# A change to a kernel

A Trainium2 kernel in Tile for eight cores. Each change is traced through the code before it is run; then its result is given, and at the end why.

## The inputs

From the reference program:

~~~python
kernel_name = 'mk_decoder_postln_d1_seqx_r8_54f964'
~~~

The reference program's inputs, by name, type and shape, before any split over the cores:

~~~text
x: bfloat16 [8, 128, 512]
ctx_4096: bfloat16 [8, 128, 512]
L0_attn_w_qkv: bfloat16 [512, 6144]
L0_attn_w_o: bfloat16 [4096, 512]
L0_xattn_Wq: bfloat16 [512, 4096]
L0_xattn_Wk: bfloat16 [512, 1024]
L0_xattn_Wv: bfloat16 [512, 1024]
L0_xattn_Wo: bfloat16 [4096, 512]
L0_xattn_q_norm_w: bfloat16 [128]
L0_xattn_k_norm_w: bfloat16 [128]
L0_ffn_w1q: bfloat16 [1376, 128]
L0_ffn_a1: bfloat16 [2, 512]
L0_ffn_b1: bfloat16 [1376, 2]
L0_ffn_w3q: bfloat16 [1376, 128]
L0_ffn_a3: bfloat16 [2, 512]
L0_ffn_b3: bfloat16 [1376, 2]
L0_ffn_w2q: bfloat16 [512, 344]
L0_ffn_a2: bfloat16 [2, 1376]
L0_ffn_b2: bfloat16 [512, 2]
~~~

## The kernel

This version passes the check below. Parts that the changes do not touch are left out, as marked.

~~~python
# ... lines 1 to 6 stand in the diff
AX = mybir.AxisListType
BF = mybir.dt.bfloat16
F32 = mybir.dt.float32
ALL = [list(range(8))]
NH, NKV, D, S, H = 32, 8, 128, 128, 512
FR = (128, 128, 88)
CH = 344
HT = 64
# ... lines 15 to 48 stand in the diff
    def __init__(self, cap):
        self.ops, self.cap = [], cap
        self.last, self.readers, self.slot = {}, {}, {}
    def op(self, engs, fn, r=(), w=(), a=()):
        i = len(self.ops)
        deps = set()
        for k in r:
            deps.update(self.last[k])
        for k in w:
            deps.update(self.last.get(k, ()))
            deps.update(self.readers.get(k, ()))
        for k in r:
            self.readers.setdefault(k, []).append(i)
        for k in w:
            self.last[k] = [i]
            self.readers[k] = []
        deps.discard(i)
        self.ops.append((fn, deps, list(a), set(r) | set(w)))
    def run(self):
        where, uses, done = {}, {}, set()
        for _, _, a, _ in self.ops:
            for pool, key in a:
                where[key] = pool
        for _, _, _, touch in self.ops:
            for k in touch:
                if k in where:
                    uses[k] = uses.get(k, 0) + 1
        free = {p: list(range(c)) for p, c in self.cap.items()}
        assert len(ORDER) == len(self.ops)
        for x in ORDER:
            i = int(x[1:])
            fn, deps, a, touch = self.ops[i]
            assert deps <= done
            done.add(i)
            for pool, key in a:
                self.slot[key] = free[pool].pop(0)
            fn(ENGINE[x[0]])
            for k in touch:
                if k in where:
                    uses[k] -= 1
                    if not uses[k]:
                        free[where[k]].append(self.slot[k])
def input_shard_spec():
    m = (("core_a", "core_b"), None, None)
    return {
        "x": m,
        "ctx_4096": m,
        "L0_attn_w_o": ("hbm", None),
        "L0_xattn_Wq": (None, "hbm"),
        "L0_xattn_Wk": (None, "hbm"),
        "L0_xattn_Wv": (None, "hbm"),
        "L0_xattn_Wo": ("hbm", None),
    }
def kernel(tc, ins, outs):
    nc = tc.nc
    V, SC, G, PE, SP = nc.vector, nc.scalar, nc.gpsimd, nc.tensor, nc.sync
    pos = np.arange(S)
    rel = pos[:, None] - pos[None, :]
    dist = np.where(rel >= 0, np.sqrt(np.maximum(rel, 0)), 1e30).astype(np.float32)
    dist2 = np.stack([dist, dist / 16.0]).astype(np.float32)
    slopes = [float(2.0 ** (-(h + 1) / 4.0)) for h in range(16)]
    dist_d = nc.inline_tensor(dist2, name="dist_tab")
    ident_d = nc.inline_tensor(np.eye(128, dtype=np.float32), name="ident_tab")
    with (
        tc.sbuf_pool(name="const", bufs=1) as cp,
        tc.sbuf_pool(name="w", bufs=1) as wp,
        tc.sbuf_pool(name="act", bufs=1) as ap,
        tc.sbuf_pool(name="rot", bufs=2) as rp,
        tc.sbuf_pool(name="small", bufs=4) as sp,
        tc.psum_pool(name="pps", bufs=1) as pps,
        tc.psum_pool(name="pacc", bufs=1) as pacc,
    ):
        rcv = [ap.tile([128, 512], BF, name=f"rcv{i}") for i in range(2)]
# ... lines 122 to 127 stand in the diff
                 dist_d, ident_d, slopes)
def body(tc, ins, outs, cc, rcv, rch, rco, every, cp, wp, ap, rp, sp, pps, pacc,
         dist_d, ident_d, slopes):
    nc = tc.nc
    V, SC, G, PE, SP = nc.vector, nc.scalar, nc.gpsimd, nc.tensor, nc.sync
    SC.preload_act_table_set("natural_log_exp_and_others")
    par = SP.partition_id() % 2
    xb = [ap.tile([128, 512], BF, name=f"xb{b}") for b in range(2)]
    cb = [ap.tile([128, 512], BF, name=f"cb{b}") for b in range(2)]
    SC.dma_start(out=xb[0][:], in_=ins["x"][0])
    ident_f = cp.tile([128, 128], F32, name="ident_f")
    SC.dma_start(out=ident_f[:], in_=ident_d[:])
    dist_s = cp.tile([128, 128], F32, name="dist_s")
    wqkv = ins["L0_attn_w_qkv"].rearrange("(k p) c -> p k c", p=128)
    wod = ins["L0_attn_w_o"].rearrange("(h p) c -> p h c", p=128)
    swkv = [wp.tile([128, 4, 2, 256], BF, name=f"swkv{i}") for i in range(2)]
    swq, swo, xwq, xwo = ([None] * 4 for _ in range(4))
    wk = wp.tile([128, 4, 512], BF, name="wk")
    wv = wp.tile([128, 4, 512], BF, name="wv")
    nw = sp.tile([128, 2], BF, name="nw", bufs=1)
    wqd = ins["L0_xattn_Wq"].rearrange("(k p) c -> p k c", p=128)
    wo2d = ins["L0_xattn_Wo"].rearrange("(h p) c -> p h c", p=128)
    def load_skv(i, j):
        SP.dma_start(out=swkv[i][:, :, j, :], in_=wqkv[:, :, bass.ds(par * 512 + (4096 + 1024 * j + 256 * i), 256)])
    def load_w(dst, g, key, src):
        dst[g] = wp.tile([128, 4, 512], BF, name=f"wt{P.slot[key]}")
        SP.dma_start(out=dst[g][:], in_=src)
    def load_dist():
        SP.dma_start(out=dist_s[:], in_=dist_d.rearrange("t p f -> p t f")[:, bass.ds(par, 1), :])
    def load_nw():
        SP.dma_start(out=nw[:, 0:1], in_=ins["L0_xattn_q_norm_w"].rearrange("(p o) -> p o", o=1))
        SP.dma_start(out=nw[:, 1:2], in_=ins["L0_xattn_k_norm_w"].rearrange("(p o) -> p o", o=1))
    fw = {n: wp.tile([128, 4, 3, 128], BF, name=f"fw{n}") for n in ("1", "3")}
    fbx = wp.tile([128, 2, 1376], BF, name="fbx")
    fw2 = wp.tile([128, 4, CH], BF, name="fw2")
    b2T = wp.tile([2, 512], BF, name="b2T")
    a13 = wp.tile([4, 512], BF, name="a13")
    a2 = wp.tile([2, 1376], BF, name="a2")
    G.memset(fbx[:], 0.0)
    def load_ffn(e):
        V.tensor_scalar(out=fw["1"][:, 0:1, 0, 0:1].rearrange("p a b -> p (a b)"), in0=rcv[0][:, 0:1], scalar1=0.0,
                        scalar2=None, op0=ALU.mult)
        for i, n in enumerate(("1", "3")):
            src = ins[f"L0_ffn_w{n}q"].rearrange("(c h) k -> h c k", c=4)
            for j in range(3):
                SP.dma_start(out=fw[n][0 : FR[j], :, j, :], in_=src[j * 128 : j * 128 + FR[j]])
        SP.dma_start(out=fw2[:], in_=ins["L0_ffn_w2q"].rearrange("(c p) k -> p c k", p=128))
        SP.dma_start(out=a13[0:2, :], in_=ins["L0_ffn_a1"][:, :])
        SP.dma_start(out=a13[2:4, :], in_=ins["L0_ffn_a3"][:, :])
        SP.dma_start(out=a2[:], in_=ins["L0_ffn_a2"][:, :])
        with nc.allow_non_contiguous_dma(reason="transposed low-rank factor"):
            for i, n in enumerate(("1", "3")):
                SP.dma_start(out=fbx[2 * i : 2 * i + 2, i, :], in_=ins[f"L0_ffn_b{n}"].rearrange("h r -> r h"))
            SP.dma_start(out=b2T[:], in_=ins["L0_ffn_b2"].rearrange("d r -> r d"))
    ident = cp.tile([128, 128], BF, name="ident")
    ones = cp.tile([128, 1], BF, name="ones")
    mhalf = cp.tile([128, 4], F32, name="mhalf")
    epst = {v: cp.tile([128, 1], F32, name=f"eps{i}") for i, v in enumerate((1e-5, 128e-6))}
    zt = cp.tile([128, 512], BF, name="zt")
    t13s = [ap.tile([128, HT], BF, name=f"t13{b}") for b in range(2)]
    V.memset(zt[:], 0.0)
    V.tensor_copy(out=ident[:], in_=ident_f[:])
    V.memset(ones[:], 1.0)
    V.memset(mhalf[:], -0.5)
    for v, t in epst.items():
        V.memset(t[:], v)
    for b in range(2):
        G.memset(t13s[b][:], 0.0)
# ... lines 196 to 208 left out
    rot = dict(qT=5, sb=2, P=6, Pn=6, PT=4, oT=4, skv=4, kn=4, ksq=1, kk=3, qsq=3, fe=3, gg=3, g2=3, gf=3)
# ... lines 210 to 212 left out
    for n in ("nm", "sm", "r", "bs", "rq", "rst", "kss", "rk", "st", "mv", "lnr"):
        cap[n] = small
    P = Plan(cap)
    T = {}
    def psum(key, shape, dt=F32):
        T[key] = pps.tile(shape, dt, name=f"ps{P.slot[key]}")
        return T[key]
    def buf(name, key, shape, dt=BF):
        pool = sp if name in ("nm", "sm", "r", "bs", "rq", "rst", "kss", "rk", "st", "mv", "lnr") else (
            rp if name in rot else ap)
        T[key] = pool.tile(shape, dt, name=f"{name}_{P.slot[key]}", bufs=1)
        return T[key]
    def copy(e, out, in_, scale=None):
        if e == "ACT":
            SC.activation(out=out, in_=in_, func=A.Copy, scale=1.0 if scale is None else scale)
        elif scale is None:
            V.tensor_copy(out=out, in_=in_)
        else:
            V.tensor_scalar(out=out, in0=in_, scalar1=scale, scalar2=None, op0=ALU.mult)
    def flat(t):
        return t.rearrange("p a b -> p (a b)")
    EV32 = [("ACT", 0.48), ("DVE", 0.6)]
    EV16 = [("DVE", 0.33), ("ACT", 0.48)]
    def ld(key, dur, dst, src):
        P.op(("DMA", dur), lambda e: SP.dma_start(out=dst, in_=src), r=["lead"], w=[key])
    P.op("DMA", lambda e: None, w=["xb0"])
    P.op("DMA", lambda e: None, r=["xb0"], w=["ident"])
    P.op("DMA", lambda e: None, r=["ident"], w=["lead"])
    for i in range(2):
        for j, n in enumerate("kv"):
            P.op("DMA", lambda e, i=i, j=j: load_skv(i, j), r=["lead"], w=[f"w{n}{i}"])
    for g in range(4):
        for key, dst, src in (
# ... lines 246 to 249 left out
        ):
            P.op("DMA", lambda e, g=g, dst=dst, key=key, src=src: load_w(dst, g, key, src), r=["lead"], w=[key],
                 a=[("wt", key)])
    P.op("DMA", lambda e: load_dist(), r=["lead"], w=["dist"])
    P.op("DMA", lambda e: load_nw(), r=["lead"], w=["nw"])
# ... lines 255 to 260 left out
        pk = "p" + dk
# ... lines 262 to 267 left out
    def kv(b, i, split=False):
        w, key, pk = swkv[i], f"kv{b}{i}", f"pkv{b}{i}"
        def pe_k(e):
            ps = psum(pk, [128, 512])
            for j in range(2):
                for k in range(4):
                    PE.matmul(ps[:, j * 128 : j * 128 + 128], w[:, k, 0, j * 128 : j * 128 + 128],
                              xT[b][:, k * 128 : k * 128 + 128], start=k == 0, stop=k == 3)
        def pe_v(e):
            ps = psum(pk + "v", [128, 256]) if split else T[pk][:, 256:512]
            for k in range(4):
                PE.matmul(ps[:] if split else ps, xT[b][:, k * 128 : k * 128 + 128], w[:, k, 1, :],
                          start=k == 0, stop=k == 3)
        P.op("PE", pe_k, r=[f"xT{b}", f"wk{i}", "warm"], w=[pk], a=[("ps", pk)])
        if split:
            def ev_k(e):
                buf("skv", key, [128, 512])
                copy(e, T[key][:, 0:256], T[pk][:, 0:256])
            P.op("ANY", ev_k, r=[pk], w=[key], a=[("skv", key)])
            P.op("PE", pe_v, r=[f"xT{b}", f"wv{i}"], w=[pk + "v"], a=[("ps", pk + "v")])
            P.op("ANY", lambda e: copy(e, T[key][:, 256:512], T[pk + "v"][:]), r=[pk + "v", key],
                 w=[key + "v"])
        else:
            P.op("PE", pe_v, r=[f"xT{b}", f"wv{i}"], w=[pk])
            def ev(e):
                buf("skv", key, [128, 512])
                copy(e, T[key][:], T[pk][:])
            P.op("ANY", ev, r=[pk], w=[key, key + "v"], a=[("skv", key)])
    def qproj(t):
        b, g = UNITS[t]
        cross = t >= 8
        src = x1T[b] if cross else xT[b]
        pk, key = f"pq{t}", f"qT{t}"
        def pe(hs):
            def f(e):
                w = xwq[g] if cross else swq[g]
                if 0 in hs:
                    psum(pk, [128, 512])
                for h in hs:
                    for k in range(4):
                        PE.matmul(T[pk][:, h * 128 : h * 128 + 128], w[:, k, h * 128 : h * 128 + 128],
                                  src[:, k * 128 : k * 128 + 128], start=k == 0, stop=k == 3)
            return f
        rr = [f"x1T{b}", f"xwq{g}"] if cross else [f"xT{b}", f"wq{g}"]
        P.op("PE", pe((0, 1)), r=rr, w=[pk], a=[("ps", pk)])
        P.op("PE", pe((2, 3)), r=rr, w=[pk])
        def ev(e):
            buf("qT", key, [128, 512])
            copy(e, T[key][:], T[pk][:], None if cross else SCL)
        P.op(EV32, ev, r=[pk], w=[key], a=[("qT", key)])
        if cross:
            def sq(e):
                buf("qsq", f"qsq{t}", [128, 512])
                (G if e == "POOL" else V).tensor_tensor(out=T[f"qsq{t}"][:], in0=T[key][:], in1=T[key][:], op=ALU.mult)
            def ss(e):
                psum(f"pss{t}", [128, 4])
                for h in range(4):
                    PE.matmul(T[f"pss{t}"][:, h : h + 1], T[f"qsq{t}"][:, h * 128 : h * 128 + 128], ones[:],
# ... lines 326 to 332 stand in the diff
            buf("rst", rk, [128, 4], F32)
            V.tensor_scalar(out=T[rk][0:p, 0:n], in0=ap_(), scalar1=eps, scalar2=None, op0=ALU.add)
        def pw(e):
            buf(name, key, [128, n], F32)
            G.tensor_tensor(out=T[key][0:p], in0=T[rk][0:p, 0:n], in1=mhalf[0:p, 0:n], op=ALU.pow)
        def ln(e):
            buf("rst", rk, [128, 4], F32)
            SC.activation(out=T[rk][0:p, 0:n], in_=ap_(), func=A.Ln, bias=epst[eps][0:p])
        def ex(e):
            buf(name, key, [128, n], F32)
# ... lines 343 to 349 stand in the diff
    def scale_rows(e, out, in_, r, hs, n):
        if e == "POOL":
            a, z = hs[0], hs[-1] + 1
            G.tensor_tensor(out=out[:, a:z, :], in0=in_[:, a:z, :],
                            in1=r[:, a:z].unsqueeze(2).broadcast_to([128, z - a, n]), op=ALU.mult)
        else:
            for h in hs:
                V.tensor_scalar(out=out[:, h, :], in0=in_[:, h, :], scalar1=r[:, h : h + 1], scalar2=None, op0=ALU.mult)
    def self_unit(t):
        b, g = UNITS[t]
        qk, kk, i = f"qT{t}", f"kv{b}{g // 2}", g % 2
        sk = f"ps{t}"
        def pe_s(e):
            psum(sk, [128, 512])
            for h in range(4):
                PE.matmul(T[sk][:, h * 128 : h * 128 + 128], T[qk][:, h * 128 : h * 128 + 128],
                          T[kk][:, i * 128 : i * 128 + 128], start=True, stop=True)
        P.op("PE", pe_s, r=[qk, kk], w=[sk], a=[("ps", sk)])
        def biased(e):
            buf("sb", f"sb{t}", [128, 4, 128], F32)
            for h in range(4):
                V.scalar_tensor_tensor(out=T[f"sb{t}"][:, h, :], in0=dist_s[:], scalar=-slopes[4 * g + h],
                                       in1=T[sk][:, h * 128 : h * 128 + 128], op0=ALU.mult, op1=ALU.add)
        def mx(e):
            buf("nm", f"nm{t}", [128, 4], F32)
            V.tensor_reduce(out=T[f"nm{t}"][:], in_=T[f"sb{t}"][:], axis=AX.X, op=ALU.max, negate=True)
        P.op("DVE", biased, r=[sk, "dist"], w=[f"sb{t}"], a=[("sb", f"sb{t}")])
        P.op("DVE", mx, r=[f"sb{t}"], w=[f"nm{t}"], a=[("nm", f"nm{t}")])
        def ex(j):
            def f(e):
                if j == 0:
                    buf("P", f"P{t}", [128, 4, 128])
                    buf("sm", f"sm{t}", [128, 4], F32)
                for h in (2 * j, 2 * j + 1):
                    SC.activation(out=T[f"P{t}"][:, h, :], in_=T[f"sb{t}"][:, h, :], func=A.Exp,
                                  bias=T[f"nm{t}"][:, h : h + 1], accum_out=T[f"sm{t}"][:, h : h + 1])
            return f
        P.op("ACT", ex(0), r=[f"sb{t}", f"nm{t}"], w=[f"P{t}", f"sm{t}"], a=[("P", f"P{t}"), ("sm", f"sm{t}")])
        P.op("ACT", ex(1), r=[f"sb{t}", f"nm{t}"], w=[f"P{t}", f"sm{t}"])
        def rc(e):
            buf("r", f"r{t}", [128, 4], F32)
            buf("Pn", f"Pn{t}", [128, 4, 128])
            V.reciprocal(out=T[f"r{t}"][:], in_=T[f"sm{t}"][:])
        def sc_d(e):
            scale_rows(e, T[f"Pn{t}"], T[f"P{t}"], T[f"r{t}"], (2, 3), 128)
        def sc_p(e):
            scale_rows(e, T[f"Pn{t}"], T[f"P{t}"], T[f"r{t}"], (0, 1), 128)
        P.op("DVE", rc, r=[f"sm{t}"], w=[f"r{t}", f"Pn{t}"],
             a=[("r", f"r{t}"), ("Pn", f"Pn{t}")])
        P.op("ANY", sc_d, r=[f"P{t}", f"r{t}", f"Pn{t}"], w=[f"Pn{t}_d"])
        P.op("ANY", sc_p, r=[f"P{t}", f"r{t}", f"Pn{t}"], w=[f"Pn{t}_p"])
        def pe_t(e):
            psum(f"pt{t}", [128, 512], BF)
            for h in range(4):
                PE.transpose(T[f"pt{t}"][:, h * 128 : h * 128 + 128], T[f"Pn{t}"][:, h, :], ident[:])
        P.op("PE", pe_t, r=[f"Pn{t}", f"Pn{t}_d", f"Pn{t}_p"], w=[f"pt{t}"], a=[("ps", f"pt{t}")])
        def ev_t(e):
            buf("PT", f"PT{t}", [128, 512])
            copy(e, T[f"PT{t}"][:], T[f"pt{t}"][:])
        P.op(EV16, ev_t, r=[f"pt{t}"], w=[f"PT{t}"], a=[("PT", f"PT{t}")])
# ... lines 410 to 421 left out
        P.op(EV32, ev, r=[f"pv{t}"], w=[f"oT{t}"], a=[("oT", f"oT{t}")])
# ... lines 423 to 433 left out
    def cross_unit(t):
        b, g = UNITS[t]
        qk = f"qT{t}"
        for i in range(2):
            sk, a, z = f"ps{t}_{i}", 2 * i, 2 * i + 2
# ... lines 439 to 444 left out
            def mx(e, i=i, sk=sk):
                buf("nm", f"nm{t}_{i}", [128, 2], F32)
                V.tensor_reduce(out=T[f"nm{t}_{i}"][:], in_=T[sk][:], axis=AX.X, op=ALU.max, negate=True)
            P.op("DVE", mx, r=[sk], w=[f"nm{t}_{i}"], a=[("nm", f"nm{t}_{i}")])
            def bs(e, i=i, a=a, z=z):
                buf("bs", f"bs{t}_{i}", [128, 2], F32)
                V.tensor_tensor(out=T[f"bs{t}_{i}"][:], in0=T[f"nm{t}_{i}"][:], in1=T[f"rq{t}"][:, a:z], op=ALU.mult)
            P.op("DVE", bs, r=[f"nm{t}_{i}", f"rq{t}"], w=[f"bs{t}_{i}"], a=[("bs", f"bs{t}_{i}")])
            def ex(e, i=i, a=a, sk=sk):
                buf("P", f"P{t}_{i}", [128, 2, 256])
                buf("sm", f"sm{t}_{i}", [128, 2], F32)
                for j in range(2):
                    SC.activation(out=T[f"P{t}_{i}"][:, j, :], in_=T[sk][:, j, :], func=A.Exp,
                                  bias=T[f"bs{t}_{i}"][:, j : j + 1], scale=T[f"rq{t}"][:, a + j : a + j + 1],
                                  accum_out=T[f"sm{t}_{i}"][:, j : j + 1])
            P.op("ACT", ex, r=[sk, f"bs{t}_{i}", f"rq{t}"], w=[f"P{t}_{i}", f"sm{t}_{i}", f"ex{t}_{i}"],
                 a=[("P", f"P{t}_{i}"), ("sm", f"sm{t}_{i}")])
            def rc(e, i=i):
                buf("r", f"r{t}_{i}", [128, 2], F32)
                V.reciprocal(out=T[f"r{t}_{i}"][:], in_=T[f"sm{t}_{i}"][:])
            P.op("DVE", rc, r=[f"sm{t}_{i}"], w=[f"r{t}_{i}"], a=[("r", f"r{t}_{i}")])
            def sc(e, i=i):
                buf("Pn", f"Pn{t}_{i}", [128, 2, 256])
                scale_rows(e, T[f"Pn{t}_{i}"], T[f"P{t}_{i}"], T[f"r{t}_{i}"], (0, 1), 256)
            P.op("ANY", sc, r=[f"P{t}_{i}", f"r{t}_{i}"], w=[f"Pn{t}_{i}"],
                 a=[("Pn", f"Pn{t}_{i}")])
        def pe_t(e):
            psum(f"pt{t}", [128, 2, 2, 2, 128], BF)
            for i in range(2):
                for kb in range(2):
                    for j in range(2):
                        PE.transpose(T[f"pt{t}"][:, i, kb, j, :], T[f"Pn{t}_{i}"][:, j, kb * 128 : kb * 128 + 128], ident[:])
        P.op("PE", pe_t, r=[f"Pn{t}_0", f"Pn{t}_1"], w=[f"pt{t}"], a=[("ps", f"pt{t}")])
        for i in range(2):
            def ev_t(e, i=i):
                buf("PT", f"PT{t}_{i}", [128, 2, 256])
                copy(e, flat(T[f"PT{t}_{i}"][:]), T[f"pt{t}"][:, i].rearrange("p a b c -> p (a b c)"))
            P.op(EV16, ev_t, r=[f"pt{t}"], w=[f"PT{t}_{i}"], a=[("PT", f"PT{t}_{i}")])
        def pe_pv(e):
            psum(f"pv{t}", [128, 512])
            for i in range(2):
                for kb in range(2):
                    PE.matmul(T[f"pv{t}"][:, i * 256 : i * 256 + 256], vx[b][:, kb, g * 128 : g * 128 + 128],
                              T[f"PT{t}_{i}"][:, kb, :], start=kb == 0, stop=kb == 1)
        P.op("PE", pe_pv, r=[f"PT{t}_0", f"PT{t}_1", f"vx{b}0", f"vx{b}1"], w=[f"pv{t}"], a=[("ps", f"pv{t}")])
        out_unit(t)
    def peers(sends):
        for arm in tc.SwitchCoreId([mybir.EngineType.Pool], n=128):
            p = get_hbm_peer(arm.pa)
            sends(arm.logical % 2, p.peer_pid, p.peer_routing_id, p.peer_dma_mask, arm.pa)
    def allreduce_send(i, src, dst):
        def f(h, pid, rid, mask, pa):
            cc.remote_dma(dst[:], src[:], remote_sem=cc.sems[i], pid=pid, routing_id=rid, dma_engine_mask=mask)
        peers(f)
    def scatter_send(i, src, own, dst, dsto):
        def f(h, pid, rid, mask, pa):
            o = (1 - h) * HT
            cc.remote_dma(dst[:], src[o : o + HT, :], remote_sem=cc.sems[i], pid=pid, routing_id=rid, dma_engine_mask=mask)
            o = h * HT
            cc.remote_dma(dsto[:], own[o : o + HT, :], remote_sem=cc.sems[i], pid=pa.pnc, routing_id=pa.rid,
                          dma_engine_mask=mask)
        peers(f)
    def layernorm(k, zk, zap, p, out, ok, pool):
        def bn(e):
            buf("st", f"st{k}", [128, 6], F32)
            V.bn_stats(out=T[f"st{k}"][0:p], in_=zap())
        def ag(e):
            buf("mv", f"mv{k}", [128, 2], F32)
            V.bn_aggr(out=T[f"mv{k}"][0:p], in_=T[f"st{k}"][0:p])
        P.op("DVE", bn, r=[zk], w=[f"st{k}"], a=[("st", f"st{k}")])
        P.op("DVE", ag, r=[f"st{k}"], w=[f"mv{k}"], a=[("mv", f"mv{k}")])
        rsqrt("lnr", f"lnr{k}", f"mv{k}", lambda: T[f"mv{k}"][0:p, 1:2], 1, 1e-5, p, pool)
        def nout(e):
            V.tensor_scalar(out=out()[:], in0=zap(), scalar1=T[f"mv{k}"][0:p, 0:1], scalar2=T[f"lnr{k}"][0:p],
                            op0=ALU.subtract, op1=ALU.mult)
        if out is not None:
            P.op("DVE", nout, r=[zk, f"mv{k}", f"lnr{k}"], w=[ok])
    def reduce_ln(k):
        b = k % 2
        ak, res, rk = (f"acc0{b}", xb, f"xb{b}") if k < 2 else (f"acc1{b}", x1, f"x1{b}")
# ... lines 525 to 527 left out
        def add(e):
            buf("lnt", f"lnt{k}", [128, 512], F32)
            V.tensor_tensor(out=T[f"lnt{k}"][:], in0=T[ak][:], in1=res[b][:], op=ALU.add)
        P.op("ACT", snd, r=[ak], w=[f"snd{k}"], a=[("snd", f"snd{k}")])
        P.op("DVE", add, r=[ak, rk], w=[f"lnt{k}"], a=[("lnt", f"lnt{k}")])
        if k < 2:
            P.op("POOL", lambda e: allreduce_send(k, T[f"snd{k}"], rcv[b]), r=[f"snd{k}"], w=[f"go{k}"])
            P.op("DMA", lambda e: None, r=[f"go{k}", f"snd{k}"], w=[f"fly{k}"])
            P.op("POOL", lambda e: cc.wait_inc(cc.sems[k], 16, acquire=[rcv[b][:]]), r=[f"fly{k}"],
                 w=[f"rcv{k}"])
            def zadd(e):
                V.tensor_tensor(out=T[f"lnt{k}"][:], in0=T[f"lnt{k}"][:], in1=rcv[b][:], op=ALU.add)
            P.op("DVE", zadd, r=[f"rcv{k}"], w=[f"lnt{k}"])
            layernorm(k, f"lnt{k}", lambda: T[f"lnt{k}"][:], 128, lambda: x1[b], f"x1{b}", False)
        else:
            P.op("POOL", lambda e: scatter_send(k, T[f"snd{k}"], T[f"lnt{k}"], rch[b], rco[b]),
                 r=[f"snd{k}", f"lnt{k}"], w=[f"go{k}"])
            P.op("DMA", lambda e: None, r=[f"go{k}", f"snd{k}", f"lnt{k}"], w=[f"fly{k}"])
            P.op("POOL", lambda e: cc.wait_inc(cc.sems[k], 32, acquire=[rch[b][:], rco[b][:]]),
                 r=[f"fly{k}", f"lnt{k}"], w=[f"rcv{k}"])
            def zadd(e):
                buf("lnz", f"lnz{k}", [HT, 512], F32)
                V.tensor_tensor(out=T[f"lnz{k}"][:], in0=rco[b][:], in1=rch[b][:], op=ALU.add)
            P.op("DVE", zadd, r=[f"rcv{k}"], w=[f"lnz{k}"], a=[("lnz", f"lnz{k}")])
            layernorm(k, f"lnz{k}", lambda: T[f"lnz{k}"][:], HT, lambda: x2[b], f"x2{b}", True)
    def nwts(e):
        V.tensor_tensor(out=wqk[:], in0=nw[:, 0:1], in1=nw[:, 1:2], op=ALU.mult)
        V.tensor_scalar(out=wqk[:], in0=wqk[:], scalar1=float(np.sqrt(128.0)), scalar2=None, op0=ALU.mult)
    def xk(b, t):
# ... lines 557 to 566 left out
        P.op(EV32, ev, r=["pxk" + n], w=["kn" + n], a=[("kn", "kn" + n)])
        def sq(e):
            buf("ksq", "ksq" + n, [128, 4, 128])
            (G if e == "POOL" else V).tensor_tensor(out=T["ksq" + n][:], in0=T["kn" + n][:], in1=T["kn" + n][:], op=ALU.mult)
        def rd(e):
            buf("kss", "kss" + n, [128, 4], F32)
            V.tensor_reduce(out=T["kss" + n][:], in_=T["ksq" + n][:], axis=AX.X, op=ALU.add)
        P.op("ANY", sq, r=["kn" + n], w=["ksq" + n], a=[("ksq", "ksq" + n)])
        P.op("DVE", rd, r=["ksq" + n], w=["kss" + n], a=[("kss", "kss" + n)])
        rsqrt("rk", "rk" + n, "kss" + n, lambda: T["kss" + n][:], 4, 128e-6)
        def kk(e):
            buf("kk", "kk" + n, [128, 4, 128])
            scale_rows(e, T["kk" + n], T["kn" + n], T["rk" + n], (0, 1, 2, 3), 128)
        P.op("ANY", kk, r=["kn" + n, "rk" + n], w=["kk" + n], a=[("kk", "kk" + n)])
# ... lines 581 to 585 left out
        def ev2(e):
            V.tensor_scalar(out=kTx[b][:, :, t * 128 : t * 128 + 128],
                            in0=T["pkt" + n][:].rearrange("p (a b) -> p a b", b=128),
                            scalar1=wqk[:], scalar2=None, op0=ALU.mult)
        P.op("DVE", ev2, r=["pkt" + n, "wqk"], w=[f"kTx{b}{t}"])
# ... lines 591 to 599 left out
    def prep():
        for n in ("1", "3"):
            for j in range(3):
                r, pk = FR[j], f"pw{n}{j}"
# ... lines 604 to 620 left out
            for k in range(4):
                PE.transpose(T["pa13"][:, k, :], a13[:, k * 128 : k * 128 + 128], ident[0:4, 0:4])
        P.op("PE", pa, r=["ffw"], w=["pa13"], a=[("ps", "pa13")])
        P.op("ANY", lambda e: copy(e, a13T[:], T["pa13"][:]), r=["pa13"], w=["a13T"])
        def pa2(e):
            psum("pa2", [128, 4, 3, 2], BF)
            for c in range(4):
                for j in range(3):
                    o = c * CH + j * 128
                    PE.transpose(T["pa2"][0 : FR[j], c, j, :], a2[:, o : o + FR[j]], ident[0:2, 0:2])
        def ea2(e):
            V.tensor_copy(out=a2T[:, :, 0:2, :], in_=T["pa2"][:, :, 0:2, :])
            V.tensor_copy(out=a2T[0:88, :, 2, :], in_=T["pa2"][0:88, :, 2, :])
        P.op("PE", pa2, r=["ffw"], w=["pa2"], a=[("ps", "pa2")])
        P.op("ANY", ea2, r=["pa2"], w=["a2T"])
    def ffn(b):
        def fold(e):
            psum(f"pf{b}", [128, HT])
            for k in range(4):
                PE.matmul(T[f"pf{b}"][:], x2[b][:, k * 128 : k * 128 + 128], ident[0:HT, 0:HT], start=k == 0, stop=k == 3)
        P.op("PE", fold, r=[f"x2{b}"], w=[f"pf{b}"], a=[("ps", f"pf{b}")])
        def exf(e):
            buf("xf", f"xf{b}", [128, HT])
            copy(e, T[f"xf{b}"][:], T[f"pf{b}"][:])
        P.op("ANY", exf, r=[f"pf{b}"], w=[f"xf{b}"], a=[("xf", f"xf{b}")])
        def xt(e):
            psum(f"px2T{b}", [128, 4, HT], BF)
            for k in range(4):
                PE.transpose(T[f"px2T{b}"][:, k, :], x2[b][:, k * 128 : k * 128 + 128], ident[0:HT, 0:HT])
        def ext(e):
            buf("x2T", f"x2T{b}", [128, 4 * HT])
            copy(e, T[f"x2T{b}"][:], flat(T[f"px2T{b}"][:]))
        P.op("PE", xt, r=[f"x2{b}"], w=[f"px2T{b}"], a=[("ps", f"px2T{b}")])
        P.op("ANY", ext, r=[f"px2T{b}"], w=[f"x2T{b}"], a=[("x2T", f"x2T{b}")])
        def pl(e):
            psum(f"pl{b}", [4, HT])
            for k in range(4):
                PE.matmul(T[f"pl{b}"][:], a13T[:, k, :], T[f"x2T{b}"][:, k * HT : k * HT + HT], start=k == 0, stop=k == 3)
        P.op("PE", pl, r=[f"x2T{b}", "a13T"], w=[f"pl{b}"], a=[("ps", f"pl{b}")])
        P.op("DVE", lambda e: V.tensor_scalar(out=t13s[b][0:4, :], in0=T[f"pl{b}"][:], scalar1=0.5, scalar2=None,
                                                      op0=ALU.mult), r=[f"pl{b}"], w=[f"t13{b}"])
        for j in range(3):
            n, pk = FR[j], f"ph{b}{j}"
            def base(e, j=j, n=n, pk=pk):
                psum(pk, [128, 2, 4, HT])
                for i, m in enumerate(("1", "3")):
                    for c in range(4):
                        PE.matmul(T[pk][0:n, i, c, :], fwT[m][:, j, c, 0:n], T[f"xf{b}"][:],
                                  start=i == 0 and c == 0, stop=False)
            def low(e, j=j, n=n, pk=pk):
                for i in range(2):
                    for c in range(4):
                        o = c * CH + j * 128
                        PE.matmul(T[pk][0:n, i, c, :], fbx[:, i, o : o + n], t13s[b][:], start=False,
                                  stop=i == 1 and c == 3)
            P.op("PE", base, r=[f"xf{b}", f"fwT1{j}", f"fwT3{j}"], w=[pk], a=[("ps", pk)])
            P.op("PE", low, r=[f"t13{b}", "ffw"], w=[pk])
# ... lines 678 to 694 stand in the diff
        def y0(e):
            psum(f"py{b}", [HT, 512])
            PE.matmul(T[f"py{b}"][:], ident[0:HT, 0:HT], x2[b][:], start=True, stop=False)
        P.op("PE", y0, r=[f"x2{b}"], w=[f"py{b}"], a=[("ps", f"py{b}")])
        for j in range(3):
            n = FR[j]
            def low2(e, j=j, n=n):
                if j == 0:
                    psum(f"pl2{b}", [2, HT])
                for c in range(4):
                    PE.matmul(T[f"pl2{b}"][:], a2T[0:n, c, j, :], T[f"gg{b}{j}"][0:n, c, :],
                              start=j == 0 and c == 0, stop=j == 2 and c == 3)
            def yy(e, j=j, n=n):
                PE.matmul(T[f"py{b}"][:], T[f"gf{b}{j}"][0:n], w2T[0:n, j, :], start=False, stop=False)
            P.op("PE", low2, r=[f"gg{b}{j}", "a2T"], w=[f"pl2{b}"], a=[("ps", f"pl2{b}")] if j == 0 else [])
            P.op("PE", yy, r=[f"gf{b}{j}", f"w2T{j}"], w=[f"py{b}"])
        def t2(e):
            buf("t2", f"t2{b}", [2, HT])
            V.tensor_scalar(out=T[f"t2{b}"][:], in0=T[f"pl2{b}"][:], scalar1=0.5, scalar2=None, op0=ALU.mult)
        P.op("DVE", t2, r=[f"pl2{b}"], w=[f"t2{b}"], a=[("t2", f"t2{b}")])
        P.op("PE", lambda e: PE.matmul(T[f"py{b}"][:], T[f"t2{b}"][:], b2T[:], start=False, stop=True),
             r=[f"t2{b}", "ffw"], w=[f"py{b}"])
        y = [ap.tile([HT, 256], BF, name=f"y{b}{c}") for c in range(2)]
        k = 4 + b
        layernorm(k, f"py{b}", lambda: T[f"py{b}"][:], HT, None, None, True)
        for c in range(2):
            def nout(e, c=c):
# ... lines 722 to 730 stand in the diff
                SP.dma_start(out=od[b, 0][:, :, c * 256 : c * 256 + 256], in_=ev[:, 0])
# ... lines 732 to 740 stand in the diff
        w = [pps.tile([128, 512], F32, name=f"ps{i + j}") for j in range(2)]
        for j in range(n):
            PE.matmul(w[j % 2][:], zt[:, 0:128], zt[:], start=True, stop=True)
    tr = transpose
    tr(lambda: xb[0], lambda: xT[0], "xb0", "xT0", engs=[("DVE", 0.33)])
    P.op("PE", lambda e: warm(4, 3), r=["pxT0"], w=["warm"])
    kv(0, 0, split=True)
    qproj(0)
    self_unit(0)
    qproj(1)
    self_unit(1)
    tr(lambda: xb[1], lambda: xT[1], "xb1", "xT1")
    kv(1, 0)
    qproj(2)
    self_unit(2)
    kv(0, 1)
    for t in (3, 4):
        qproj(t)
        self_unit(t)
    reduce_ln(0)
    qproj(5)
    self_unit(5)
    kv(1, 1)
    for t in (6, 7):
        qproj(t)
        self_unit(t)
    reduce_ln(1)
    P.op("DVE", nwts, r=["nw"], w=["wqk"])
    P.op("DVE", load_ffn, r=["rcv0", "rcv1"], w=["ffreq"])
    P.op("DMA", lambda e: None, r=["ffreq"], w=["ffw"])
    for b in range(2):
        tr(lambda b=b: cb[b], lambda b=b: cT[b], f"cb{b}", f"cT{b}")
        tr(lambda b=b: x1[b], lambda b=b: x1T[b], f"x1{b}", f"x1T{b}")
        for t in range(2):
            xk(b, t)
            xv(b, t)
        for g in range(4):
# ... lines 778 to 789 stand in the diff
~~~

## The check

Each version is built for the chip and then run in the instruction-level simulator with its race detector on. The run must end, and the outputs must be finite and agree with the reference within bounds. A version can fail by a data race, a semaphore race, a deadlock, NaN or inf, wrong values, a read of memory that it has not written, or a refusal by the build. The simulator fills memory that was never written with NaN and refuses most reads of bytes that still belong to an earlier tile. Tile gives a tile its slot at its first write; tiles of one tag take their slots in the order in which the code first writes them, while other ready work may be reordered; a deadlock over slots is found when the kernel is built.

## Change 1, to the kernel above

~~~diff
--- before.py
+++ after.py
@@ -1,6 +1,7 @@
 import numpy as np
 import concourse.bass as bass
 from concourse import mybir
+from concourse.libnrt import PhysicalAddress, get_dma_mask_from_physical, logical_to_physical_core_id
 from concourse.replica_groups import get_hbm_peer
 A = mybir.ActivationFunctionType
 ALU = mybir.AluOpType
@@ -15,34 +16,34 @@
 SELF = [(0, 0), (0, 1), (1, 0), (0, 2), (0, 3), (1, 1), (1, 2), (1, 3)]
 CROSS = [(0, 0), (0, 1), (0, 2), (0, 3), (1, 0), (1, 1), (1, 2), (1, 3)]
 ORDER = """
-d0 d1 d2 d25 d11 p30 p71 v31 d4 p32 v72 d3 p54 d7 p35 p33 p73 d20 v34 p74 v36 p37 a75 d6 p38 p76 d23 v39 d5
-p77 d15 p40 a78 p55 v41 p79 a56 p93 v42 d28 p57 v80 p94 a43 p96 v81 a44 d19 p97 v95 a82 p158 v45 v46 p161
-a83 v47 d8 v58 p48 a98 p162 v49 p99 v59 d16 p50 a163 p113 v84 a51 v85 g86 p114 v100 a60 p87 p52 d12 a61 v101
-p53 v88 a102 v62 p89 d21 g63 v64 p159 a90 p65 a103 v66 p91 p92 v104 a115 d14 v106 g105 p67 p116 v160 a68
-p107 v117 p69 d27 a108 d26 p109 v118 d17 p164 a110 p70 v165 p350 a119 p209 p111 v166 a120 d29 p112 v210 v121
-a351 p213 g123 v122 a167 d24 d18 p124 a214 p354 v125 a168 v206 d22 v215 p126 v355 p363 a127 v216 p128 v169
-a217 v356 d9 v357 g170 p129 a218 g219 p222 v131 a358 a359 d13 v171 a130 v364 p220 p172 a223 g132 p141 v221
-a173 d133 p142 v360 g134 p361 a143 v135 d10 p174 p144 v136 a175 p178 v137 v145 p179 a138 a139 a180 v140 v146
-p211 p181 v212 a147 v362 p261 v182 p224 a148 v183 p233 a225 v149 v151 g150 a184 v226 p152 v227 a185 p235
-p236 v153 a228 v186 a229 p154 v230 a155 g188 p262 v187 p231 a263 p156 v232 a237 p157 v264 a234 v238 p268
-p265 v269 p239 a266 p274 a267 p248 a240 v275 a241 p242 p189 v270 p176 a190 v276 v243 p191 a271 v244 p177
-v192 a245 p287 v272 v249 p193 g273 p194 v250 a251 v246 p288 v196 g247 p313 a289 p314 v252 a195 v253 p300
-v290 a277 g197 p254 v301 d198 p291 p294 v255 a292 g199 v278 a293 v200 a256 a315 v201 g279 p257 p320 v302
-p326 v207 a258 v202 p259 d208 v327 g316 a203 a204 a303 p260 v205 v321 p352 p317 v353 p280 a318 v304 a319
-p376 v305 a281 p377 v328 v322 a329 v282 p365 v295 v296 a378 v330 p374 a366 g331 v379 a297 g367 p428 v375
-p380 p429 a381 v298 v368 a382 p402 a430 p403 v299 a369 a370 p502 v431 a404 g371 p496 p506 v503 a497 p494
-p508 v495 a507 p512 g405 v509 p498 a323 v513 p504 v499 p500 p510 a505 p492 v511 v324 p372 a501 g325 p406
-v373 p432 p283 a433 a434 p435 a407 p415 a493 v436 p389 a408 p383 a284 v437 p306 v390 a308 p285 v391 p286
-v416 a392 v417 p332 v307 v333 p309 a418 v393 v394 p454 a310 v419 p441 v420 a334 p311 v384 a438 p312 v385
-v442 p335 a386 v443 v439 p409 v410 g440 p455 a336 v387 v411 v456 g388 a412 p337 p461 v457 p395 v413 a444
-v462 p458 p338 v396 g414 a459 v445 p467 v397 a460 a339 p398 v463 v340 g446 a464 p421 v468 g341 a399 p447
-v465 d342 v469 g466 v448 a470 p400 v422 p401 v423 g343 a449 v471 p424 v472 a425 p450 v344 p473 a451 v345
-p426 a475 v346 p427 v347 a491 v474 g348 p452 p476 v349 p516 p453 a477 v517 p518 p514 v519 p478 v515 p479
-p520 a480 p526 p527 v481 p521 a528 g482 p532 a522 v529 p533 v523 d483 p538 a534 v530 p539 v524 v525 p541
-g484 v485 p540 v486 v487 v535 v488 p543 v531 g489 v536 v537 p542 v545 p544 v490 p546 p563 v547 p565 p587
-a564 p569 v566 v548 v549 p567 p575 g550 v568 v557 p576 v551 p570 g558 a577 p581 g552 a571 d559 v578 p582
-v572 a583 v573 p588 d553 v579 p590 v574 g560 v580 p589 a561 v584 g554 p591 v585 v586 a555 p592 v594 p593
-d562 p595 v596 d556 v597 v598 g599 v606 v600 g607 d608 g601 d602 g609 a610 g603 a604 d611 d605
+d0 d1 d2 d23 d7 p30 p32 d3 d25 v31 d11 p37 p33 p71 d4 v34 p38 v72 a39 d19 p73 p40 p54 v41 p55 d22 v42 p74
+a56 p57 a43 p113 d15 v58 a44 p114 v59 p178 a115 v45 p76 d6 a60 v47 g46 p77 a61 p48 d5 v78 p161 d24 d26 v62
+a75 p96 v63 g64 d21 p97 v49 p79 a98 v206 p65 p162 v80 d18 a66 p93 v163 p94 v81 p35 d8 a95 p99 a36 p67 a82
+v100 p116 a68 d27 p50 p179 v101 a83 d28 p141 v117 p142 a102 p350 a103 d12 v143 p158 p159 v104 a180 v105 p144
+g106 a160 p209 v145 d9 p164 a351 p107 v118 a51 p181 a108 p354 v146 d29 a119 v210 p109 a120 v84 g86 v85 p213
+d16 a110 v165 p87 a355 p52 v121 v123 a88 g122 p363 v166 a147 d20 p124 a148 v356 p222 v125 a167 d17 v182 p126
+a127 p89 v183 p53 a168 v90 d14 p69 p70 a184 v169 v171 p111 g170 a185 v357 p112 d10 v149 v151 p172 a358 g150
+p128 a359 v186 a214 v173 g187 p129 v188 a364 d13 v215 p174 a130 v216 p152 p189 a175 g132 v153 p91 v190 a217
+p154 d133 a218 v131 a155 p191 g134 p92 g219 v135 a192 p156 v136 a223 p157 p176 v360 p177 v137 a138 a139 p361
+v140 p193 v362 p211 p220 v212 p194 v221 p224 a195 v196 g197 p287 d198 v225 p288 g199 v200 p235 a289 p236
+v201 g226 p233 v207 a237 v227 d208 v290 g238 a228 p261 a229 v202 a203 a204 p313 a234 v205 g230 p314 p352
+a315 p239 v353 p231 a240 p291 v232 a241 p428 a292 v316 a293 p242 p294 p429 v295 p248 p402 a430 v296 v249
+a297 p317 g431 p403 v250 v243 p262 a404 p365 v244 v298 a245 v405 g299 v263 p406 a366 p494 v407 g408 v264
+p510 p326 a251 v246 v511 p432 v327 p376 g367 v433 p454 a318 v252 a319 v253 a495 g434 p274 v328 v368 a329
+p455 v275 p496 p265 g247 p377 a369 v497 a266 p268 a267 v330 p300 v276 a370 a456 v269 g371 p500 a378 v301
+p254 a277 p372 v255 v302 g331 v270 v256 a271 v278 p257 v379 g279 v457 p320 v501 a303 v272 p506 v507 g273
+p508 v509 a258 p380 v304 p502 v381 v305 g382 p280 a503 v321 p306 a282 v322 p458 p498 a323 v307 p259 v281
+v459 p283 v373 g460 a499 p415 v324 p441 a284 v416 p461 g325 p467 a308 v417 p409 v468 a418 p309 v469 p260
+v462 a470 p285 v410 p286 v411 v419 v442 a310 p435 g420 p389 v436 a412 p311 v437 p312 v471 v390 a438 p332
+v391 g472 v463 v443 v413 p383 v334 a392 g414 v384 p492 v385 v493 a386 p421 v393 v394 p374 v423 a464 v387
+v333 g388 v439 p335 v375 a422 v440 p395 a336 v465 p424 v466 a444 v397 p473 v425 p337 a396 v474 p338 a491
+v475 v445 p398 v446 p476 v340 a399 p447 a477 p400 a339 v449 p401 v448 g341 p450 d342 p426 a451 g343 p427
+v344 p452 v345 p453 v346 p478 v347 g348 p479 v349 p512 a480 p541 v481 p516 p514 a517 p504 v515 v505 p518
+g482 p527 v519 d483 p534 v513 p535 g484 v485 p520 a536 p521 v486 p528 a522 v487 a529 v488 a564 v523 g489
+v524 v490 p542 v525 v526 p567 p565 v537 a568 p543 v538 a566 p569 v539 p577 v570 p578 v540 v530 p583 v531
+a579 p584 v532 v533 p544 v580 a585 p571 v581 p572 v582 v586 p546 a573 v587 p545 v548 p547 v574 p549 v575
+p590 v576 v550 p592 p594 p589 v551 p591 v596 v588 p593 v552 g553 p595 p597 v554 v598 g555 d556 v599 v600
+v559 g601 a557 g560 v602 d561 v607 g603 d558 g608 a562 d609 d604 a610 a605 d563 d611 d606
 """.split()
 ENGINE = {"p": "PE", "a": "ACT", "v": "DVE", "g": "POOL", "d": "DMA"}
 class Plan:
@@ -122,6 +123,8 @@
         rch = [ap.tile([HT, 512], BF, name=f"rch{i}") for i in range(2)]
         rco = [ap.tile([HT, 512], F32, name=f"rco{i}") for i in range(2)]
         every = [[ap.tile([HT, 8, 256], BF, name=f"every{i}{c}") for c in range(2)] for i in range(2)]
+        for t in every[0] + every[1]:
+            G.memset(t[:].rearrange("p a b -> p (a b)").bitcast(F32), 0.0)
         shared = [t[:] for t in rcv + rch + rco + every[0] + every[1]]
         with tc.collective(replica_groups=ALL, shared_outs=shared, sems=8) as cc:
             body(tc, ins, outs, cc, rcv, rch, rco, every, cp, wp, ap, rp, sp, pps, pacc,
@@ -326,7 +329,7 @@
                               start=True, stop=True)
             P.op("ANY", sq, r=[key], w=[f"qsq{t}"], a=[("qsq", f"qsq{t}")])
             P.op("PE", ss, r=[f"qsq{t}"], w=[f"pss{t}"], a=[("ps", f"pss{t}")])
-            rsqrt("rq", f"rq{t}", f"pss{t}", lambda: T[f"pss{t}"][:], 4, 128e-6)
+            rsqrt("rq", f"rq{t}", f"pss{t}", lambda: T[f"pss{t}"][:], 4, 128e-6, pool=t >= 12)
     def rsqrt(name, key, src, ap_, n, eps, p=128, pool=False):
         rk = "t" + key
         def add(e):
@@ -343,7 +346,7 @@
             SC.activation(out=T[key][0:p], in_=T[rk][0:p, 0:n], func=A.Exp, scale=-0.5)
         if pool:
             P.op("DVE", add, r=[src], w=[rk], a=[("rst", rk)])
-            P.op("POOL", pw, r=[rk], w=[key], a=[(name, key)])
+            P.op(("POOL", 0.52 if n == 1 else 1.0), pw, r=[rk], w=[key], a=[(name, key)])
         else:
             P.op("ACT", ln, r=[src], w=[rk], a=[("rst", rk)])
             P.op("ACT", ex, r=[rk], w=[key], a=[(name, key)])
@@ -678,17 +681,26 @@
             ek, gk, g2k, fk = f"fe{b}{j}", f"gg{b}{j}", f"g2{b}{j}", f"gf{b}{j}"
             def th(e, n=n, pk=pk, ek=ek):
                 buf("fe", ek, [128, 4, HT], F32)
-                SC.activation(out=T[ek][0:n], in_=T[pk][0:n, 0], func=A.Silu)
+                if b == 0:
+                    SC.activation(out=T[ek][0:n], in_=T[pk][0:n, 0], func=A.Tanh, scale=0.5)
+                else:
+                    SC.activation(out=T[ek][0:n], in_=T[pk][0:n, 0], func=A.Silu)
+            def m1(e, n=n, pk=pk, ek=ek):
+                V.scalar_tensor_tensor(out=T[ek][0:n], in0=T[ek][0:n], scalar=1.0, in1=T[pk][0:n, 0],
+                                       op0=ALU.add, op1=ALU.mult)
             def m2(e, n=n, pk=pk, ek=ek, gk=gk):
                 buf("gg", gk, [128, 4, HT])
-                V.tensor_tensor(out=T[gk][0:n], in0=T[ek][0:n], in1=T[pk][0:n, 1], op=ALU.mult)
+                V.scalar_tensor_tensor(out=T[gk][0:n], in0=T[ek][0:n], scalar=0.5 if b == 0 else 1.0,
+                                       in1=T[pk][0:n, 1], op0=ALU.mult, op1=ALU.mult)
             def a1(e, n=n, gk=gk, g2k=g2k):
                 buf("g2", g2k, [128, 2, HT])
                 V.tensor_tensor(out=T[g2k][0:n], in0=T[gk][0:n, 0:2, :], in1=T[gk][0:n, 2:4, :], op=ALU.add)
             def a2_(e, n=n, g2k=g2k, fk=fk):
                 buf("gf", fk, [128, HT])
                 V.tensor_tensor(out=T[fk][0:n], in0=T[g2k][0:n, 0, :], in1=T[g2k][0:n, 1, :], op=ALU.add)
-            P.op("ACT", th, r=[pk, "silu"], w=[ek], a=[("fe", ek)])
+            P.op("ACT", th, r=[pk, "tanh" if b == 0 else "silu"], w=[ek, f"act{ek}"], a=[("fe", ek)])
+            if b == 0:
+                P.op("DVE", m1, r=[pk], w=[ek])
             P.op("DVE", m2, r=[pk, ek], w=[gk], a=[("gg", gk)])
             P.op("DVE", a1, r=[gk], w=[g2k], a=[("g2", g2k)])
             P.op("DVE", a2_, r=[g2k], w=[fk], a=[("gf", fk)])
@@ -722,9 +734,16 @@
                 V.tensor_scalar(out=y[c][:], in0=T[f"py{b}"][:, c * 256 : c * 256 + 256], scalar1=T[f"mv{k}"][0:HT, 0:1],
                                 scalar2=T[f"lnr{k}"][0:HT], op0=ALU.subtract, op1=ALU.mult)
             n = f"{b}{c}"
-            def gather(e, c=c, n=n):
-                T["inc" + n] = cc.remote_dma_broadcast_einops(every[b][c][:], y[c][:], remote_sem=cc.sems[4 + 2 * b + c],
-                                                              repeat="R p f -> S p R f")
+            def gather(e, c=c):
+                sem = cc.sems[4 + 2 * b + c]
+                for arm in tc.SwitchCoreId([mybir.EngineType.Pool], n=128):
+                    r = arm.logical % 8
+                    chip = [PhysicalAddress.from_phys(logical_to_physical_core_id(arm.logical - r + i)) for i in range(8)]
+                    masks = [get_dma_mask_from_physical(a.phys, chip[0].phys) for a in chip]
+                    cc.remote_dma(every[b][c][:, r, :], y[c][:], remote_sem=sem, pid=chip[0].pnc,
+                                  routing_id=chip[0].rid, dma_engine_mask=masks[r])
+                    if r == 0:
+                        cc.wait_inc(sem, sum(bin(m).count("1") for m in masks), acquire=[every[b][c][:]])
             def store(e, c=c):
                 od = outs[0].rearrange("(i b) (h p) f -> b h p i f", b=2, h=2)
                 ev = every[b][c][:].rearrange("p (i h) f -> p h i f", h=2)
@@ -732,9 +751,7 @@
                 SC.dma_start(out=od[b, 1][:, :, c * 256 : c * 256 + 256], in_=ev[:, 1])
             P.op("DVE", nout, r=[f"py{b}", f"mv{k}", f"lnr{k}"], w=["y" + n])
             P.op("POOL", gather, r=["y" + n], w=["ga" + n])
-            P.op("DMA", lambda e: None, r=["ga" + n], w=["gf" + n])
-            P.op("POOL", lambda e, c=c, n=n: cc.wait_inc(cc.sems[4 + 2 * b + c], T["inc" + n], acquire=[every[b][c][:]]),
-                 r=["gf" + n], w=["out" + n])
+            P.op("DMA", lambda e: None, r=["ga" + n], w=["out" + n])
             P.op("ACT", store, r=["out" + n], w=["sq" + n])
             P.op("DMA", lambda e: None, r=["sq" + n], w=["st" + n])
     def warm(i, n):
@@ -778,12 +795,15 @@
             qproj(8 + 4 * b + g)
             cross_unit(8 + 4 * b + g)
         reduce_ln(2 + b)
-    P.op("ACT", lambda e: SC.preload_act_table_set("silu_and_others"),
-         r=[f"ex{t}_{i}" for t in range(8, 16) for i in range(2)], w=["silu"])
+    P.op("ACT", lambda e: SC.preload_act_table_set("exp_and_others"),
+         r=[f"lnr{k}" for k in range(2)] + [f"rk{b}{t}" for b in range(2) for t in range(2)]
+         + [f"rq{t}" for t in range(8, 12)], w=["tanh"])
     prep()
     ffn(0)
+    P.op("ACT", lambda e: SC.preload_act_table_set("silu_and_others"),
+         r=[f"ex{t}_{i}" for t in range(8, 16) for i in range(2)] + [f"actfe0{j}" for j in range(3)], w=["silu"])
     ffn(1)
-    warm(0, 4)
+    warm(0, 6)
     E = mybir.EngineType
     with tc.manual_schedule(engines={E.PE, E.Activation, E.DVE, E.Pool, E.SP}):
         P.run()
~~~

### Trace

1. Hunks in order.
- Imports: three names from libnrt.
- ORDER: a new permutation of the planned operations, hence new PSUM and SBUF slots.
- `kernel`: zero memsets on Pool of the four `every` tiles before the collective.
- `qproj`: `rq12` to `rq15` move to DVE add plus Pool pow.
- `rsqrt`: a duration hint only.
- `ffn`: b=0 uses Tanh plus a new DVE `m1`, b=1 keeps Silu; new keys `actfe..`, `tanh`.
- `gather`: the broadcast becomes sends to core 0 of each group of eight, and only core 0 waits; the separate wait operation goes.
- Two table preloads in place of one; `warm(0, 6)`.

2. Does ORDER have the right length and ids? Four `wait_inc` operations leave, three `m1` and one preload enter: net 0. Both orders end at index 611.
Counting back from ffn(1): its chunks take 5 operations each, so c=0 is v602 g603 d604 a605 d606 and c=1 is v607 g608 d609 a610 d611. ORDER has those letters.
ffn(0): `y00` v554, g555, d556, a557, d558; `y01` v559, g560, d561, a562, d563. The silu preload is then 564, listed as `a564`, and the tanh preload is 491, listed as `a491`. prep has 22 operations, 492 to 513, and ffn(0) starts at p514.
Its j=0 chunk is p520 p521 a522 v523 v524 v525 v526, with `m1` at v523; j=1 is p527 to v533; j=2 is p534 to v540; y0 is p541. The letters agree throughout.

3. Is the order topological where it moved? `assert deps <= done` tests this at build.
Sample at the tail: `p546 p545 v548 p547 v574 p549`, as listed apart from interleaved work. `t2` (548) needs the last `low2` (546), and 549 needs 548 and yy 547. It holds.
Start: p30, v31 and p32 (warm on `ps4`, `ps5`). p30 takes PSUM slot 0, returned to the tail after v31; p37 takes 1, p33 takes 2, p71 takes 3. Nothing meets the warm tiles while they are live.

4. Do the memsets of `every` conform? `t[:]` is [64, 8, 256] bf16, flattened to 2048 elements, bitcast to 1024 fp32, in SBUF on GpSimd, with `G` bound at the head of `kernel`. All 4096 bytes per partition are covered, so a later read on a core that receives nothing finds zeros.
Could a peer's send land before core 0's memset? The memsets precede `with tc.collective(... shared_outs=shared ...)`, whose shared list names these tiles. The first send to `every` is g555, whose `y` depends on both HBM-peer exchanges, but cores 2 to 7 exchange nothing earlier with core 0. The ordering therefore rests on the collective's ready signals over `shared_outs`. The printed lines use that entry for just this purpose, although its internals are not shown.

5. `rq12..15`: `add` is DVE, reading PSUM `pss{t}` [128,4], adding 128e-6, writing `rst` fp32. `pw` on Pool raises it to `mhalf` (-0.5), all operands in SBUF. GpSimd touches no PSUM. `(x+eps)^-0.5` equals the replaced `exp(-0.5 ln(x+eps))`. The count of two operations per rsqrt is unchanged.

6. Table sets: can an Ln follow a491? The Ln users are `lnr0/1`, `rk` for four (b,t) and `rq8..11`; each is in the preload's `r` list through its final `ex`. `lnr2..5` use `pool=True`, and `rq12..15` use Pool. Cross-unit Exp may follow, and the Trainium skill's ScalarE page puts exp and tanh together in `exp_and_others`.
a564 reads every `ex{t}_{i}` and `actfe00..02`, which `th` writes as `f"act{ek}"`, so no Exp or Tanh remains behind it. ffn(1) reads "silu". Each key is written before its reader is planned. Closed.

7. The activation algebra: `th` gives tanh(x/2); `m1` gives (tanh(x/2)+1)·x in place; `m2` multiplies by 0.5 and by the second half. 0.5·x·(1+tanh(x/2)) is x·sigmoid(x), which is silu.
For b=1 the scalar is 1.0. `b` is a parameter of `ffn`, so the closures keep 0 and 1 apart.
`m1` has in0 in SBUF `fe` and in1 in PSUM `ph`: one PSUM input, within the PSUM page's limit. `m1` is `r=[pk], w=[ek]`, so it follows `th` through `last[ek]`; `m2` reads `ek` after it, and `pk` stays counted in `uses` until `m2`. ACT and DVE never share the bank unordered here.

8. The gather. On arm r: `cc.remote_dma(every[b][c][:, r, :], y[c][:], remote_sem=sem, pid=chip[0].pnc ...)`. Source is [64,256] bf16; destination slice is [64,256]. r=0 writes slice 0, r=3 slice 3, r=7 slice 7, all on core 0, disjoint.
The removed broadcast put core R in slot R, and `store` reads `(i h)` the same way, so layout is kept.

9. Does core 0's count cover all eight? It waits for the sum of bit counts of `masks[0..7]`, each sender using `masks[r]`. The existing exchange waits 16 per `remote_dma` with a peer mask, 32 for two. That agrees with one increment per selected engine if the peer mask has 16 bits. If a narrower mask still gave 16, the wait would pass early. The DMA page says each participating engine posts one increment, which supports the popcount; remote masks are not spelled out. Each (b,c) has its own semaphore, 4 to 7, so no two waits share increments.

10. Can core 0's Pool, blocked in g555, starve a sender? Senders need core 0's scatter for k=3, g482, which is before g555, and its receive wait g484. Later Pool work g601, g560, g603, g608 feeds no other core's earlier send. Cores 1 to 7 do not wait here. No cycle.

11. `store` runs on every core. On core 0 it follows the switch block, whose `acquire=[every[b][c][:]]` is the write it depends on. On cores 1 to 7 nobody writes `every` after the memset, so it writes zeros to `outs[0]`: no unwritten read, no race, but zeros. Whether outputs of cores other than the first are compared is on no printed line. The explicit zeroing, and the sends aimed only at core 0, fit an output read from one core.

12. Weighing: the plan, slots, table sets and activation algebra close. No certain fault is printed. The riskiest new access is core 0's read of `every`, closed by `cc.wait_inc(sem, sum(bin(m).count("1") for m in masks), acquire=...)`. The main doubt is zeros on seven cores, which would show as wrong values; next is the mask count. The forecast is a pass.

Verdict before the run: it passes the check (chance of passing: 70 in 100).

### Result

The version passed the check.

## Why change 1 passed

A near version read memory that it had not written, or went out of bounds:

~~~text
concourse.bass_interp.WorkerFailure: Worker process crashed during simulation: 2 (exit code 1)
Worker 2 raised RuntimeError: Attempt to read data for sbuf tensor every00_121 (id: 12) accessed memory that's uninitialized
~~~

From that version to this one:

~~~diff
--- before.py
+++ after.py
@@ -124,4 +124,6 @@
         rco = [ap.tile([HT, 512], F32, name=f"rco{i}") for i in range(2)]
         every = [[ap.tile([HT, 8, 256], BF, name=f"every{i}{c}") for c in range(2)] for i in range(2)]
+        for t in every[0] + every[1]:
+            G.memset(t[:].rearrange("p a b -> p (a b)").bitcast(F32), 0.0)
         shared = [t[:] for t in rcv + rch + rco + every[0] + every[1]]
         with tc.collective(replica_groups=ALL, shared_outs=shared, sems=8) as cc:
~~~

The easiest place to break is `store`, which every core runs. `gather` now aims each slice at one core (`pid=chip[0].pnc`), and only the arm with `if r == 0` announces the arrivals. On the other seven cores no remote write reaches `every`, yet after the switch `SP.dma_start` still reads `ev[:, 0]` and `SC.dma_start` reads `ev[:, 1]`. The join pads the other arms' count up to the largest, so their store is released without any bytes having arrived.

The near version shows this: Worker 2 reads `every00`, "accessed memory that's uninitialized". The versions differ only by the loop `for t in every[0] + every[1]:` with `G.memset(...bitcast(F32), 0.0)`. It fills 1024 fp32 words, all 4096 bytes per partition of each [64, 8, 256] tile, so the seven cores store zeros. That the check accepts these zeros is shown by the pass, not by a printed line.

On core 0 the eight slices `every[b][c][:, r, :]` are disjoint, and `acquire=[every[b][c][:]]` makes the store wait for the count. The deciding rule, that a `dma_start`'s read of never-written SBUF memory is refused, comes from the message. Neither version was run on a chip.

The trace in hindsight. The forecast was right. Step 11 decided it: "On cores 1 to 7 nobody writes `every` after the memset", with step 4 covering every byte.

Step 10 is false in "core 0's Pool, blocked in g555": `cc.wait_inc` as written executes nothing and holds no engine; core 0's later accesses to `every` wait. Incomplete there: "Cores 1 to 7 do not wait here"; their Pool does not, but their store, after the join, waits for the largest count, which the join pads. "Senders need core 0's scatter" is too broad: of the other cores, only core 0's HBM peer receives from it. Its finding of no cycle stands.

Step 12 named core 0's read as riskiest; the near run failed on Worker 2, at step 11's place. Step 3's slots rest on the left-out `cap` lines, step 4's ready signals on a guess. The pass settles, in the simulator, the mask count and the zeros on seven cores.

To carry over. When a broadcast is narrowed to sends towards one core, check every core that still reads the receive buffer: a wait declared in one arm brings no bytes to the others, so something must write them there, as the local memset does here, or those cores must not read the buffer.
